# A change to a kernel

A Trainium2 kernel in raw Bass. Each change is traced through the code before it is run; then its result is given, and at the end why.

## The inputs

From the reference program:

~~~python
kernel_name = 'mk_lm_tower_d1_tok_ids768_r4_43e9fb'
~~~

The reference program's inputs, by name, type and shape:

~~~text
x: int32 [64, 128]
L0_tok_weight: float32 [50257, 192]
L0_attn_gate1: float32 []
L0_attn_in_proj_w: float32 [1030, 192]
L0_attn_conv_w: float32 [640, 4]
L0_attn_conv_b: float32 [640]
L0_attn_dt_bias: float32 [6]
L0_attn_A_log: float32 [6]
L0_attn_D: float32 [6]
L0_attn_norm_w: float32 [384]
L0_attn_out_proj_w: float32 [192, 384]
L0_ffn_Wsc: float32 [192, 4]
L0_ffn_bsc: float32 [4]
L0_ffn_W1c: float32 [4, 192, 768]
L0_ffn_b1c: float32 [4, 768]
L0_ffn_W2c: float32 [4, 768, 192]
L0_ffn_b2c: float32 [4, 192]
L0_ffn_Wsu: float32 [192, 4]
L0_ffn_bsu: float32 [4]
L0_ffn_W1u: float32 [4, 192, 768]
L0_ffn_b1u: float32 [4, 768]
L0_ffn_W2u: float32 [4, 768, 192]
L0_ffn_b2u: float32 [4, 192]
~~~

## The kernel

This version passes the check below. Parts that the changes do not touch are left out, as marked.

~~~python
from contextlib import ExitStack
import concourse.bass as bass
from concourse import mybir
F32 = mybir.dt.float32
I32 = mybir.dt.int32
BF16 = mybir.dt.bfloat16
ALU = mybir.AluOpType
ACT = mybir.ActivationFunctionType
AX = mybir.AxisListType
ds = bass.ds
P = 128
SEQS, L = 64, 128
NT = SEQS * L
D = 192
DB = D - P
GS = 4
NG = SEQS // GS
GL = GS * L
INNER, STATE, TAPS, HD = 384, 128, 4, 64
HEADS = INNER // HD
XBC = INNER + 2 * STATE
XT, ZT = XBC // P, INNER // P
PROJ = 2 * INNER + 2 * STATE + HEADS
F = 768
FC = F // P
FH = F // 2
NE = 4
CAP = NT // NE
LIST = NT
NLIST = NE * LIST + P
DUMMY = NT
UT = 4
TL = UT * P
TT = (NT // TL + NE, (NT - CAP) // TL + NE)
TS = NT // TL
BITS = 28
SEARCH = BITS // UT
LISTING = SEARCH + 2
CREDIT = 1
MAGIC = 12582912.0
QMAX, QEPS, LNEPS = 127.0, 1e-8, 1e-5
NO_SLOT = 40000.0
STEPS = dict(quant=4, clip=4, tap=10, dt0=1, soft=12, ssd=4, h1=2, pick1=2, pick2=11, find=6)
def wait(eng, sem, value):
    if not (isinstance(value, int) and value <= 0):
        eng.wait_ge(sem, value)
def wait_apart(eng, sem, value, marks):
    if not (isinstance(value, int) and value <= 0):
        eng.wait_ge(sem, value)
        if not isinstance(value, int):
            eng.sem_inc(marks, 1)
class Chain:
    def __init__(self, eng, sem, turn, steps):
        self.eng, self.sem, self.base, self.steps, self.n = eng, sem, turn * steps, steps, 0
    def __call__(self, ins, marks=None):
        self.n += 1
        ins.then_inc(self.sem, 1)
        if marks is None:
            self.eng.wait_ge(self.sem, self.base + self.n)
        else:
            wait_apart(self.eng, self.sem, self.base + self.n, marks)
    def end(self):
        assert self.n == self.steps, (self.n, self.steps)
def stages(i, u):
    it = 4 * i + u
    return [it - k if not isinstance(it, int) or 0 <= it - k < NG else None for k in range(5)]
def earlier(i, u, k):
    return 2 * i + (u - k) // 2
def pipeline(eng, body):
    for u in range(4):
        body(0, u)
    with eng.Fori(1, NG // 4) as i:
        for u in range(4):
            body(i, u)
    for u in range(4):
        body(NG // 4, u)
def build(nc, A, out):
    with ExitStack() as ctx:
        def sb(name, shape, dt=F32, c=ctx):
            return c.enter_context(nc.sbuf_tensor(name, shape, dt))
        def sem(name):
            return ctx.enter_context(nc.semaphore(name))
        def bank(name):
            return ctx.enter_context(nc.psum_tensor(name, [P, 512], F32))
        hr_dram = nc.dram_tensor("hr_dram", [NT + P, 2 * D], F32, kind="Internal").ap()
        list_c = nc.dram_tensor("list_c", [NLIST, 1], I32, kind="Internal").ap()
        list_u = nc.dram_tensor("list_u", [NLIST, 1], I32, kind="Internal").ap()
# ... lines 88 to 91 left out
        lt = sb("lt", [P, P])
        gt = sb("gt", [P, P])
        neghalf = sb("neghalf", [P, GS])
        fill = sb("fill", [P, NLIST // P], I32)
        zrow = sb("zrow", [P, 2 * D])
        tok = sb("tok", [P, SEQS], I32)
        xids = sb("xids", [P, SEQS + GS], I32)
        w4 = sb("w4", [P, NE])
        conf = sb("conf", [P, SEQS])
        ohc = sb("ohc", [P, SEQS, NE])
        ohu = sb("ohu", [P, SEQS, NE])
        acc = sb("acc", [P, GS + 1, NE])
        w1a = sb("w1a", [P, NE * F])
        w1b = sb("w1b", [P, NE * FH])
        w2s = sb("w2s", [P, NE * FC * D])
        b1s, b2s = sb("b1s", [P, NE * FC]), sb("b2s", [P, NE * D])
        turn_of = [sb(f"turn_of{m}", [1, 2, TT[m] + 1], I32) for m in range(2)]
        turns_n = [sb(f"turns_n{m}", [1, 1], I32) for m in range(2)]
        lst = sb("lst", [1, 4, NE])
        trow = sb("trow", [1, 4, TT[0] + 1])
        slot_u = sb("slot_u", [P, SEQS], I32)
        iota = sb("iota", [1, TT[0] + 1])
        base_e = sb("base_e", [1, NE])
        a = ctx.enter_context(ExitStack())
        win_a, win_b = sb("win_a", [P, PROJ], c=a), sb("win_b", [DB, PROJ], c=a)
        cw, cb = sb("cw", [P, XT, TAPS], c=a), sb("cb", [P, XT], c=a)
        wo = sb("wo", [P, ZT, D], c=a)
        nw, dskip = sb("nw", [P, ZT], c=a), sb("dskip", [P, ZT], c=a)
        dtb, nega = sb("dtb", [P, HEADS], c=a), sb("nega", [P, HEADS], c=a)
        gate = sb("gate", [P, 1], c=a)
        wr_a, wr_b, rb = sb("wr_a", [P, 2 * NE], c=a), sb("wr_b", [DB, 2 * NE], c=a), sb("rb", [P, 2 * NE], c=a)
        gidx = sb("gidx", [P, 2, GS], I32, c=a)
        gath = sb("gath", [P, 2, GS, D], c=a)
        h0 = sb("h0", [P, GS, D], c=a)
        xn = sb("xn", [P, GS, D], c=a)
        hx = sb("hx", [P, 4, GS, D], c=a)
        q1 = sb("q1", [P, 3, GS], c=a)
        st1, mv1 = sb("st1", [P, GS, 6], c=a), sb("mv1", [P, GS, 2], c=a)
        ve1, rstd1 = sb("ve1", [P, 2, GS], c=a), sb("rstd1", [P, 2, GS], c=a)
        xt_a, xt_b = sb("xt_a", [P, 2, GL], c=a), sb("xt_b", [DB, 2, GL], c=a)
        xbc = sb("xbc", [P, 2, XT, GL], c=a)
        zs = sb("zs", [P, 2, ZT, GL], c=a)
        dtr, dab, dtu = (sb(n, [P, 2, GS, HEADS], c=a) for n in ("dtr", "dab", "dtu"))
        dts, dta = sb("dts", [P, 2, GS, HEADS], c=a), sb("dta", [P, 2, GS, HEADS], c=a)
        sp1, sp2, sp3 = (sb(n, [P, GS, HEADS], c=a) for n in ("sp1", "sp2", "sp3"))
        seg_l = sb("seg_l", [P, 2, HEADS, P], c=a)
        dec = sb("dec", [P, 2, HEADS, P], c=a)
        mix = sb("mix", [P, 2, HEADS, P], c=a)
        cbm = sb("cbm", [P, P], c=a)
        xd = sb("xd", [P, 2, INNER], c=a)
        ybuf = sb("ybuf", [P, 2, ZT, GL], c=a)
        ysq = sb("ysq", [P, ZT, GL], c=a)
        ms, rs = sb("ms", [P, GS], c=a), sb("rs", [P, GS], c=a)
        hr = sb("hr", [P, 2, GS, 2 * D], c=a)
        st2, mv2 = sb("st2", [P, GS, 6], c=a), sb("mv2", [P, GS, 2], c=a)
        ve2, rstd2, nm2 = (sb(n, [P, GS], c=a) for n in ("ve2", "rstd2", "nm2"))
        x2t_a, x2t_b = sb("x2t_a", [P, GL], c=a), sb("x2t_b", [DB, GL], c=a)
        lg, dl, el, pk = (sb(n, [P, GS, 2, NE], c=a) for n in ("lg", "dl", "el", "pk"))
        oh = sb("oh", [P, GS, 2, NE], c=a)
        m8, e8, s8 = (sb(n, [P, GS, 2], c=a) for n in ("m8", "e8", "s8"))
        dst = sb("dst", [P, GS, NE], c=a)
        dest = sb("dest", [P, GS], c=a)
        desti, toki = sb("desti", [P, 2, GS], I32, c=a), sb("toki", [P, 2, GS], I32, c=a)
        a.close()
# ... lines 156 to 172 left out
        NC = NE * SEQS + NE
        cnt_a, cnt_b, ones_b, lt_b = (sb(n, [P, w], BF16) for n, w in (("cnt_a", NC), ("cnt_b", NC), ("ones_b", P), ("lt_b", P)))
        ht = sb("ht", [P, 2, F])
        osb = sb("osb", [P, UT, D])
        tp, mm0, mm1, sg0, sg1, cx, yb, misc = (bank(n) for n in ("tp", "mm0", "mm1", "sg0", "sg1", "cx", "yb", "misc"))
        mm = [mm0, mm1]
        hid, outp = ((mm0, mm1), (sg0, sg1)), (cx, yb)
        DTC, SQC, RTC, PFC, OUTC = 0, 32, 64, 96, 128
# ... lines 181 to 184 left out
        s_ve, s_rstd, s_xn, s_hx = sem("var1"), sem("rstd1_s"), sem("xn_s"), sem("hx_s")
        s_tr1, s_xt = sem("transposed1"), sem("xt_s")
        s_mm, s_ci, s_cv, s_xbc, s_z = sem("projected"), sem("conv_started"), sem("conv_done"), sem("xbc_s"), sem("z_s")
        s_zc = sem("z_copied")
        s_nm2, s_nr2 = sem("mean_times_rstd"), sem("shift2_s")
        s_dtp, s_dab, s_u, s_dt = sem("dt_projected"), sem("dt_abs"), sem("dt_exp"), sem("dt_s")
        s_sl, s_sg, s_e, s_cx, s_xd, s_m, s_yp, s_yd, s_y2 = (sem(n) for n in (
            "seg_left", "seg_sums", "decays", "cb_and_x", "xd_s", "mixed", "y_product", "y_read", "y_gated"))
        s_sq, s_sqa, s_ssq, s_ms, s_rs, s_o, s_h1, s_ve2, s_rstd2, s_xn2 = (sem(n) for n in (
            "y_squared", "y_squares_added", "y_sums", "mean_square", "rms", "out_product", "h1_s", "var2", "rstd2_s", "xn2_s"))
        s_tr2, s_x2t, s_rt, s_d, s_el, s_oh, s_pf, s_dest = (sem(n) for n in (
            "transposed2", "x2t_s", "routers", "logits", "router_exp", "one_hot", "prefixes", "dest_s"))
        s_st = [sem(f"stored{p}") for p in range(2)]
        s_sc = [sem(f"listed{p}") for p in range(2)]
        c_pool, c_sqa = sem("pool_chain"), sem("chain_squares")
        ch = {n: sem(f"chain_{n}") for n in STEPS}
        s_cmp, s_cnt, s_tab, s_slot = sem("compared"), sem("counted"), sem("tiles_listed"), sem("slots_found")
        s_s4 = sem("slot_copied")
        s_scd = sem("listed")
        s_su = [sem(f"listed_u{p}") for p in range(2)]
        s_dts, s_free = sem("dt_values"), sem("stage_a_done")
        marks_dve, marks_pe, marks_pool, marks_act, marks_sp = (
            sem(f"marks_{n}") for n in ("dve", "pe", "pool", "act", "sp"))
        c_setup, c_find = sem("chain_setup"), sem("chain_lists")
        block = ctx.enter_context(nc.Block())
        hr_by_seq = hr_dram[0:NT, :].rearrange("(b l) c -> l b c", l=L)
        n_wa = 16 * 16
        n_w = 16 * (2 + 4 * NE)
        def of_both(name):
            return [sem(f"{name}{m}") for m in range(2)]
        f_w, f_c, f_t, f_x, f_m1, f_ge, f_m2, f_r, f_o = (of_both(n) for n in (
            "turn_weights", "tile_ids_copied",
            "tile_transposed", "tile_x", "tile_hidden_product", "tile_gelu", "tile_out_product", "tile_rest", "tile_out"))
        f_id, f_g, f_s = ([[sem(f"{n}{m}_{u}") for u in range(UT)] for m in range(2)]
                          for n in ("tile_ids", "tile_gathered", "tile_scattered"))
        s_first = sem("first_mixture_done")
        def turn(i, body):
            for u in range(UT):
                body(i, u, i * UT + u)
        def turns(eng, m, body, start=1):
            n = 2 + eng.value_load(turns_n[m][0:1, 0:1], min_val=0, max_val=TT[m] - 2)
            with eng.Fori(start, TT[m]) as i:
                with eng.If(i < n):
                    turn(i, body)
            return n
        def load_biases(eng, to, names, done):
            for dst_, name in zip(to, names):
                eng.dma_start(dst_[:, :], A[name]).then_inc(done, 16)
        def load_expert(eng, e, to, names, done):
            w1a_, w1b_, w2_ = to
            w1, w2 = (A[n] for n in names)
            eng.dma_start(w1a_[:, ds(e * F, F)], w1[ds(e, 1), 0:P, :].rearrange("e p f -> p (e f)")).then_inc(done, 16)
            for n in range(2):
                eng.dma_start(w1b_[n * DB:(n + 1) * DB, ds(e * FH, FH)],
                              w1[ds(e, 1), P:D, n * FH:(n + 1) * FH].rearrange("e p f -> p (e f)")).then_inc(done, 16)
            eng.dma_start(w2_[:, ds(e * FC * D, FC * D)].rearrange("p (c n) -> p c n", c=FC),
                          w2[ds(e, 1), :, :].rearrange("e (c p) n -> p (e c) n", p=P)).then_inc(done, 16)
        def experts_sp(sp, m):
            sp.wait_ge(s_tab, m + 1)
            if m == 0:
                sp.wait_ge(s_fill, 48)
                for p in range(2):
                    sp.wait_ge(s_sc[p], 64 * (NG // 2))
            else:
                for p in range(2):
                    sp.wait_ge(s_su[p], 64 * (NG // 2))
                sp.wait_ge(s_first, 1)
            lists = (list_c, list_u)[m]
            def body(i, u, t):
                row = sp.value_load(turn_of[m][0:1, 0, ds(i, 1)], min_val=0, max_val=NLIST - TL)
                wait_apart(sp, f_c[m], UT * (i - 1) + u + 1, marks_sp)
                wait_apart(sp, f_g[m][u], 16 * (m + 1) * i, marks_sp)
                sp.dma_start(ids[:, u, :], lists[ds(row + u * P, P), :]).then_inc(f_id[m][u], 16)
            turn(0, body)
            turns(sp, m, body)
        @block.sync
        def _(sp):
            sp.dma_start(xids[:, 0:SEQS], A["x_t"]).then_inc(s_ids, 16)
            for dst_, src in (
                (win_a[:, :], A["w_in"][0:P, :]), (win_b[:, :], A["w_in"][P:D, :]),
                (cw[:, :, :], A["conv_w"].rearrange("(m p) k -> p m k", p=P)),
                (cb[:, :], A["conv_b"]),
                (dtb[:, :], A["dt_bias"]), (nega[:, :], A["a_log"]), (dskip[:, :], A["d_skip"]),
                (nw[:, :], A["norm_w"]), (gate[:, :], A["gate"]),
                (wo[:, :, :], A["w_out"].rearrange("(m p) n -> p m n", p=P)),
                (wr_a[:, :], A["w_route"][0:P, :]), (wr_b[:, :], A["w_route"][P:D, :]), (rb[:, :], A["b_route"]),
                (w4[:, :], A["w4"]), (iota[:, :], A["iota"]), (base_e[:, :], A["base_e"]),
            ):
                sp.dma_start(dst_, src).then_inc(s_wa, 16)
            sp.wait_ge(s_const, 1)
            for lst_ in (list_c, list_u):
                sp.dma_start(lst_.rearrange("(p n) o -> p (n o)", p=P), fill[:, :]).then_inc(s_fill, 16)
            sp.dma_start(hr_dram[NT:NT + P, :], zrow[:, :]).then_inc(s_fill, 16)
            sp.wait_ge(s_xn, 1)
            load_biases(sp, (b1s, b2s), ("b1c", "b2c"), s_wc)
            for e in range(NE):
                load_expert(sp, e, (w1a, w1b, w2s), ("w1c", "w2c"), s_wc)
            def body(i, u):
                g = stages(i, u)[3]
                if g is not None:
                    sp.wait_ge(s_xn2, g + 1)
                    sp.dma_start(hr_by_seq[:, ds(GS * g, GS), :], hr[:, (u + 1) % 2, :, :]).then_inc(s_st[(u + 1) % 2], 16)
            pipeline(sp, body)
            experts_sp(sp, 0)
            experts_sp(sp, 1)
        @block.gpsimd
        def _(pool):
            chain = [0]
            def link(ins):
                chain[0] += 1
                ins.then_inc(c_pool, 1)
                pool.wait_ge(c_pool, chain[0])
# ... lines 297 to 315 left out
            def gather(g, u):
                p = u % 2
                wait_apart(pool, s_ve, g - 1, marks_pool)
                nc.gpsimd.tensor_copy(gidx[:, p, :], xids[:, ds(GS * g, GS)]).then_inc(s_idx, 1)
                wait_apart(pool, s_idx, g + 1, marks_pool)
                for j in range(GS):
                    nc.gpsimd.indirect_dma_start(
                        out=gath[:, p, j, :], out_offset=None, in_=A["table"][:, :],
                        in_offset=bass.IndirectOffsetOnAxis(ap=gidx[:, p, j:j + 1], axis=0)).then_inc(s_gath[p], 16)
            def body(i, u):
                g1, g2, g3, g4, g5 = stages(i, u)
                def seg_left(g, p, j):
                    wait_apart(pool, s_dt, g + 1, marks_pool)
                    wait_apart(pool, s_sg, GS * g + j - 1, marks_pool)
                    nc.gpsimd.tensor_tensor(seg_l[:, j % 2, :, :], le[:, :].unsqueeze(1).broadcast_to([P, HEADS, P]),
                                            dta[:, p, j, :].unsqueeze(2).broadcast_to([P, HEADS, P]),
                                            ALU.mult).then_inc(s_sl, 1)
                def gate_y(j):
                    if g3 is None:
                        return
                    p, js = u % 2, slice(j * L, (j + 1) * L)
                    if j == 0:
                        wait_apart(pool, s_z, g3 + 1, marks_pool)
                        wait_apart(pool, s_zc, ZT * (g3 + 1), marks_pool)
                    wait_apart(pool, s_yd, GS * g3 + j + 1, marks_pool)
                    nc.gpsimd.tensor_tensor(ybuf[:, p, :, js], ybuf[:, p, :, js], zs[:, p, :, js], ALU.mult).then_inc(s_y2, 1)
                if g4 is not None:
                    wait_apart(pool, s_sq, g4 + 1, marks_pool)
# ... lines 344 to 397 left out
            pipeline(pool, body)
            def list_dropped(i, p, half):
                g = 2 * i + p
                if half == 0:
                    wait_apart(pool, s_su[p], 64 * i, marks_pool)
                    nc.gpsimd.tensor_copy(slot4[:, p, :], slot_u[:, ds(GS * g, GS)])
                    nc.gpsimd.tensor_copy(tok4[:, p, :], tok[:, ds(GS * g, GS)]).then_inc(s_s4, 1)
                    wait_apart(pool, s_s4, g + 1, marks_pool)
                for j in range(GS // 2 * half, GS // 2 * (half + 1)):
                    nc.gpsimd.indirect_dma_start(
                        out=list_u[:, :], out_offset=bass.IndirectOffsetOnAxis(ap=slot4[:, p, j:j + 1], axis=0),
                        in_=tok4[:, p, j:j + 1], in_offset=None,
                        bounds_check=NE * LIST - 1, oob_is_err=False).then_inc(s_su[p], 16)
            def experts(m):
                def gather_tile(i, u, t):
                    wait_apart(pool, f_id[m][u], 16 * (i + 1), marks_pool)
                    wait_apart(pool, f_r[m], t - UT + 1, marks_pool)
                    wait_apart(pool, f_t[m], t - UT + 1, marks_pool)
                    nc.gpsimd.indirect_dma_start(
                        out=xg[:, u, :], out_offset=None, in_=hr_dram[:, :],
                        in_offset=bass.IndirectOffsetOnAxis(ap=ids[:, u, :], axis=0)).then_inc(f_g[m][u], 16)
                    if m == 1:
                        nc.gpsimd.indirect_dma_start(
                            out=og[:, u, :], out_offset=None, in_=out_rows,
                            in_offset=bass.IndirectOffsetOnAxis(ap=ids[:, u, :], axis=0),
                            bounds_check=NT - 1, oob_is_err=False).then_inc(f_g[m][u], 16)
                def scatter_tile(u, t):
                    wait_apart(pool, f_o[m], t + 1, marks_pool)
                    wait_apart(pool, f_c[m], t + 1, marks_pool)
                    nc.gpsimd.indirect_dma_start(
                        out=out_rows, out_offset=bass.IndirectOffsetOnAxis(ap=ids_s[:, u, :], axis=0),
                        in_=osb[:, u, :], in_offset=None, bounds_check=NT - 1, oob_is_err=False).then_inc(f_s[m][u], 16)
                def keep_numbers(u, t, i):
                    wait_apart(pool, f_s[m][u], 16 * i, marks_pool)
                    nc.gpsimd.tensor_copy(ids_s[:, u, :], ids[:, u, :]).then_inc(f_c[m], 1)
                def body(i, u, t, between=None):
                    if not (isinstance(t, int) and t < 1):
                        keep_numbers((u - 1) % UT, t - 1, i if u else i - 1)
                    gather_tile(i, u, t)
                    if between is not None:
                        between()
                    if not (isinstance(t, int) and t < UT):
                        scatter_tile(u, t - UT)
                def listing_turn(i):
                    for u in range(UT):
                        body(i, u, i * UT + u, lambda: list_dropped(i - LISTING, u // 2, u % 2))
                turn(0, body)
                turn(1, body)
                if m == 0:
# ... lines 447 to 453 left out
                    for g in range(TS - LISTING, NG // 2):
                        for k in range(4):
                            list_dropped(g, k // 2, k % 2)
                else:
                    n = turns(pool, m, body, 2)
                keep_numbers(UT - 1, UT * n - 1, n - 1)
# ... lines 460 to 470 left out
        def _(act):
            act.wait_ge(s_wa, n_wa)
            nc.scalar.activation(nega[:, :], nega[:, :], ACT.Exp).then_inc(s_pe_, 1)
            nc.scalar.activation(gate[:, :], gate[:, :], ACT.Exp, scale=-1.0).then_inc(s_sig, 1)
            def body(i, u):
                g1, g2, g3, g4, g5 = stages(i, u)
                def decays(j):
                    if g3 is None:
                        return
                    act.wait_ge(s_sg, GS * g3 + j + 1)
                    wait(act, s_m, GS * g3 + j - 1)
                    nc.scalar.activation(dec[:, j % 2, 0:3, :], sg0[:, 0:3 * P].rearrange("p (h s) -> p h s", h=3), ACT.Exp)
                    nc.scalar.activation(dec[:, j % 2, 3:6, :], sg1[:, 0:3 * P].rearrange("p (h s) -> p h s", h=3),
                                         ACT.Exp).then_inc(s_e, 1)
                def start(m):
# ... lines 486 to 488 left out
                    if m == 0:
                        wait(act, s_y2, GS * (g2 - 1))
                    act.wait_ge(s_mm, (XT + ZT) * g2 + m + 1)
                    if m < XT:
                        nc.scalar.activation(xbc[:, p, m, :], mm[m % 2][:, :], ACT.Identity, bias=cb[:, m:m + 1],
                                             scale=cw[:, m, TAPS - 1:TAPS]).then_inc(s_ci, 1)
                    elif m == XT:
                        nc.scalar.copy(zs[:, p, m - XT, :], mm[m % 2][:, :]).then_inc(s_zc, 1)
                    else:
                        nc.scalar.activation(zs[:, p, m - XT, :], mm[m % 2][:, :], ACT.Silu).then_inc(s_zc, 1)
                def silus():
                    if g2 is None:
                        return
                    p = (u + 1) % 2
                    act.wait_ge(s_cv, XT * (g2 + 1))
                    nc.scalar.activation(xbc[:, p, :, :], xbc[:, p, :, :], ACT.Silu).then_inc(s_xbc, 1)
                    act.wait_ge(s_zc, ZT * g2 + 1)
                    nc.scalar.activation(zs[:, p, 0, :], zs[:, p, 0, :], ACT.Silu).then_inc(s_z, 1)
                def from_tp(g, k, half):
                    rows = (P, DB)[half]
                    if g is None:
                        return
                    if k == 2:
                        act.wait_ge(s_tr2, 2 * g + half + 1)
                        wait(act, s_rt, CREDIT + g)
                        nc.scalar.copy((x2t_a, x2t_b)[half][:, :], tp[0:rows, :]).then_inc(s_x2t, 1)
                    else:
                        act.wait_ge(s_tr1, 2 * g + half + 1)
                        wait(act, s_mm, (XT + ZT) * (g - 1))
                        nc.scalar.copy((xt_a, xt_b)[half][:, u % 2, :], tp[0:rows, :]).then_inc(s_xt, 1)
                decays(0)
                if g2 is not None:
                    act.wait_ge(s_dab, g2 + 1)
                    nc.scalar.activation(dtu[:, (u + 1) % 2, :, :], dab[:, (u + 1) % 2, :, :], ACT.Exp,
                                         scale=-1.0).then_inc(s_u, 1)
                start(0)
                from_tp(g5, 2, 0)
                from_tp(g5, 2, 1)
                if g4 is not None:
                    act.wait_ge(s_y2, GS * (g4 + 1))
                    wait(act, s_ssq, g4)
                    nc.scalar.activation(ysq[:, :, :], ybuf[:, (u + 1) % 2, :, :], ACT.Square).then_inc(s_sq, 1)
                start(1)
                decays(1)
                start(2)
                start(3)
                decays(2)
                start(4)
                if g5 is not None:
                    act.wait_ge(s_d, CREDIT + g5 + 1)
                    wait(act, s_oh, CREDIT + g5)
                    nc.scalar.activation(el[:, :, :, :], dl[:, :, :, :], ACT.Exp).then_inc(s_el, 1)
                start(5)
                decays(3)
# ... lines 543 to 555 left out
            def experts(m):
                b1_ = (b1s, b1s_u)[m]
                def copy_x(T, u):
                    act.wait_ge(f_t[m], T + 1)
                    wait(act, f_m1[m], T - 1)
                    nc.scalar.copy(fx_a[:, u % 2, :], tp[:, 0:P])
                    for n in range(2):
                        last = nc.scalar.copy(fx_b[n * DB:(n + 1) * DB, u % 2, :], tp[0:DB, P:2 * P])
                    last.then_inc(f_x[m], 1)
                def gelus(T, u, e):
                    wait(act, f_m2[m], T - 1)
                    wait_apart(act, f_m1[m], T + 1, marks_act)
                    for k in range(FC):
                        c = k % 3
                        last = nc.scalar.activation(ht[:, u % 2, k * P:(k + 1) * P], hid[u % 2][k // 3][:, c * P:(c + 1) * P],
                                                    ACT.Gelu, bias=b1_[:, ds(e * FC + k, 1)])
                    last.then_inc(f_ge[m], 1)
                def body(i, u, t):
                    if not (isinstance(t, int) and t == 0):
                        e = act.value_load(turn_of[m][0:1, 1, ds(i if u else i - 1, 1)], min_val=0, max_val=NE - 1)
                    copy_x(t, u)
                    if not (isinstance(t, int) and t == 0):
                        gelus(t - 1, (u - 1) % UT, e)
                turn(0, body)
                if m == 0:
                    load_biases(act, (b1s_u, b2s_u), ("b1u", "b2u"), s_wu)
                    with act.Fori(1, NE + 1) as i:
                        turn(i, body)
                        load_expert(act, i - 1, (w1a_u, w1b_u, w2s_u), ("w1u", "w2u"), s_wu)
                n = turns(act, m, body, NE + 1 if m == 0 else 1)
                e = act.value_load(turn_of[m][0:1, 1, ds(n - 1, 1)], min_val=0, max_val=NE - 1)
                gelus(UT * n - 1, UT - 1, e)
            act.wait_ge(s_free, 1)
# ... lines 589 to 596 left out
        def _(pe):
            mmul = nc.tensor.matmul
            pe.wait_ge(s_const, 1)
            pe.wait_ge(s_wa, n_wa)
            pe.wait_ge(s_prep, 1)
            def body(i, u):
                g1, g2, g3, g4, g5 = stages(i, u)
                def cap(v):
                    return min(v, NG) if isinstance(v, int) else v
                def seg(j):
                    if g3 is None:
                        return
                    pe.wait_ge(s_sl, GS * g3 + j + 1)
                    wait(pe, s_e, GS * g3 + j)
                    for b, bank_ in enumerate((sg0, sg1)):
                        last = mmul(bank_[:, 0:3 * P], gt[:, :], seg_l[:, j % 2, 3 * b:3 * b + 3, :], start=True, stop=True)
                    last.then_inc(s_sg, 1)
                def cbx(j):
                    if g3 is None:
                        return
                    p, js = u % 2, slice(j * L, (j + 1) * L)
                    pe.wait_ge(s_xbc, g3 + 1)
                    wait(pe, s_xd, GS * g3 + j)
                    mmul(cx[:, 0:P], xbc[:, p, ZT, js], xbc[:, p, ZT + 1, js], start=True, stop=True)
                    for c in range(ZT):
                        last = nc.tensor.transpose(cx[:, (c + 1) * P:(c + 2) * P], xbc[:, p, c, js], ident[:, :])
                    last.then_inc(s_cx, 1)
                def y(j):
                    if g3 is None:
                        return
                    pe.wait_ge(s_m, GS * g3 + j + 1)
                    wait(pe, s_yd, GS * g3 + j)
                    for h in range(HEADS):
                        r = (h % 2) * HD
                        last = mmul(yb[r:r + HD, (h // 2) * P:(h // 2 + 1) * P], xd[:, j % 2, h * HD:(h + 1) * HD],
                                    mix[:, j % 2, h, :], start=True, stop=True)
                    last.then_inc(s_yp, 1)
                def dt():
                    if g2 is None:
                        return
                    p = (u + 1) % 2
                    pe.wait_ge(s_xt, 2 * (g2 + 1))
                    wait(pe, s_dab, g2)
                    wait(pe, s_h1, 2 * (g2 - 2))
                    if not (isinstance(g2, int) and g2 < 4):
                        pe.wait_ge(s_dest, CREDIT + g2 - 3)
                    for j in range(GS):
                        o = misc[:, DTC + j * HEADS:DTC + (j + 1) * HEADS]
                        js = slice(j * L, (j + 1) * L)
                        mmul(o, xt_a[:, p, js], win_a[:, PROJ - HEADS:PROJ], start=True, stop=False)
                        last = mmul(o, xt_b[:, p, js], win_b[:, PROJ - HEADS:PROJ], start=False, stop=True)
                    last.then_inc(s_dtp, 1)
                def project(m):
                    if g2 is None:
                        return
                    p = (u + 1) % 2
                    if m < 2:
                        wait(pe, s_zc, ZT * (g2 - 1) + m + 2)
                    elif m - 2 < XT:
                        pe.wait_ge(s_cv, XT * g2 + m - 1)
                    else:
                        pe.wait_ge(s_zc, ZT * g2 + m - 1 - XT)
                    c0 = INNER + m * P if m < XT else (m - XT) * P
                    mmul(mm[m % 2][:, :], win_a[:, c0:c0 + P], xt_a[:, p, :], start=True, stop=False)
                    mmul(mm[m % 2][:, :], win_b[:, c0:c0 + P], xt_b[:, p, :], start=False, stop=True).then_inc(s_mm, 1)
                def sums():
                    if g4 is None:
                        return
                    pe.wait_ge(s_sqa, g4 + 1)
                    wait(pe, s_ms, g4)
                    wait(pe, s_dab, cap(g4 + 2))
                    wait(pe, s_h1, 2 * g4)
                    if not (isinstance(g4, int) and g4 == 0):
                        pe.wait_ge(s_dest, CREDIT + g4 - 1)
                    for j in range(GS):
                        last = mmul(misc[:, SQC + j:SQC + j + 1], ysq[:, 0, j * L:(j + 1) * L], ones[:, 0:1],
                                    start=True, stop=True)
                    last.then_inc(s_ssq, 1)
                def out_product(q):
                    if g4 is None:
                        return
                    wait(pe, s_h1, 2 * g4 + q)
                    if q == 0:
                        pe.wait_ge(s_ms, g4 + 1)
                        wait(pe, s_d, CREDIT + g4)
                    for j in range(2):
                        for c in range(ZT):
                            last = mmul(misc[:, OUTC + j * D:OUTC + (j + 1) * D],
                                        ybuf[:, (u + 1) % 2, c, (2 * q + j) * L:(2 * q + j + 1) * L],
                                        wo[:, c, :], start=(c == 0), stop=(c == ZT - 1))
                    last.then_inc(s_o, 1)
                def to_tp(g, k, half):
                    if g is None:
                        return
                    rows, c0 = (P, DB)[half], half * P
                    if half == 0:
                        pe.wait_ge((s_xn, s_xn2)[k - 1], g + 1)
                        if k == 2:
                            wait(pe, s_x2t, CREDIT + 2 * g)
                            wait(pe, s_xt, 2 * (min(g + 4, NG) if isinstance(g, int) else g + 4))
                        else:
                            wait(pe, s_xt, 2 * g)
                            wait(pe, s_x2t, CREDIT + 2 * (g - 3))
                    else:
                        wait_apart(pe, (s_xt, s_x2t)[k - 1], (0, CREDIT)[k - 1] + 2 * g + 1, marks_pe)
                    for j in range(GS):
                        src = xn[:, j, c0:c0 + rows] if k == 1 else hr[:, u % 2, j, D + c0:D + c0 + rows]
                        last = nc.tensor.transpose(tp[0:rows, j * L:(j + 1) * L], src, ident[:, :])
                    last.then_inc((s_tr1, s_tr2)[k - 1], 1)
                def routers():
                    if g5 is None:
                        return
                    pe.wait_ge(s_x2t, CREDIT + 2 * g5 + 2)
                    wait(pe, s_d, CREDIT + g5)
                    wait(pe, s_dab, cap(g5 + 3))
                    wait(pe, s_ms, cap(g5 + 2))
                    wait(pe, s_h1, 2 * cap(g5 + 1))
                    wait(pe, s_dest, CREDIT + g5)
                    for j in range(GS):
                        o = misc[:, RTC + j * 2 * NE:RTC + (j + 1) * 2 * NE]
                        mmul(o, x2t_a[:, j * L:(j + 1) * L], wr_a[:, :], start=True, stop=False)
                        last = mmul(o, x2t_b[:, j * L:(j + 1) * L], wr_b[:, :], start=False, stop=True)
                    last.then_inc(s_rt, 1)
                def prefixes():
                    if g5 is None:
                        return
                    pe.wait_ge(s_oh, CREDIT + g5 + 1)
                    wait(pe, s_dest, CREDIT + g5)
                    wait(pe, s_h1, 2 * cap(g5 + 2))
                    mmul(misc[:, PFC:PFC + GS * NE], lt[:, :], oh[:, :, 0, :], start=True, stop=False)
                    mmul(misc[:, PFC:PFC + GS * NE], ones[:, :], acc[:, 0:GS, :], start=False, stop=True).then_inc(s_pf, 1)
                seg(0)
                dt()
                project(0)
                to_tp(g5, 2, 0)
                cbx(0)
                to_tp(g5, 2, 1)
                project(1)
                seg(1)
                y(0)
                sums()
                project(2)
                cbx(1)
                routers()
                project(3)
                seg(2)
                y(1)
                project(4)
                cbx(2)
                out_product(0)
                project(5)
                seg(3)
                y(2)
                project(6)
                out_product(1)
                cbx(3)
                to_tp(g1, 1, 0)
                project(7)
                to_tp(g1, 1, 1)
                prefixes()
                y(3)
            pipeline(pe, body)
            pe.wait_ge(s_cmp, 1)
            mmul(yb[:, 0:NE], ones[:, :], acc[:, 0, :], start=True, stop=True).then_inc(s_cnt, 1)
            def experts(m):
                w2_ = (w2s, w2s_u)[m]
                def transpose_x(i, u, T):
                    pe.wait_ge(f_g[m][u], 16 * (m + 1) * (i + 1))
                    wait(pe, f_x[m], T)
                    nc.tensor.transpose(tp[:, 0:P], xg[:, u, D:D + P], ident[:, :])
                    nc.tensor.transpose(tp[0:DB, P:2 * P], xg[:, u, D + P:2 * D], ident[:, :]).then_inc(f_t[m], 1)
                def hidden_product(i, u, T):
                    if u == 0:
# ... lines 770 to 772 left out
                    for c in range(3):
                        for n in range(2):
                            mmul(hid[u % 2][n][:, c * P:(c + 1) * P], w1a_t[:, (3 * n + c) * P:(3 * n + c + 1) * P],
                                 fx_a[:, u % 2, :], start=True, stop=False)
                        for n in range(2):
                            r = slice(n * DB, (n + 1) * DB)
                            last = mmul(hid[u % 2][n][:, c * P:(c + 1) * P], w1b_t[r, c * P:(c + 1) * P],
                                        fx_b[r, u % 2, :], start=False, stop=True)
                    last.then_inc(f_m1[m], 1)
                def out_product(i, u, T):
                    e = pe.value_load(turn_of[m][0:1, 1, ds(i, 1)], min_val=0, max_val=NE - 1)
                    pe.wait_ge(f_ge[m], T + 1)
                    wait(pe, f_o[m], T - 1)
                    for k in range(FC):
                        last = mmul(outp[u % 2][:, 0:D], ht[:, u % 2, k * P:(k + 1) * P],
                                    w2_[:, ds(e * (FC * D) + k * D, D)], start=(k == 0), stop=(k == FC - 1))
                    last.then_inc(f_m2[m], 1)
                    if m == 0:
                        count(T)
                def count(T):
                    pe.wait_ge(s_cmp, T + 2)
                    mmul(misc[:, 0:NC], ones_b[:, :], cnt_a[:, :], start=True, stop=False)
                    mmul(misc[:, 0:NC], lt_b[:, :], cnt_b[:, :], start=False, stop=True).then_inc(s_cnt, 1)
                def body(i, u, t):
                    transpose_x(i, u, t)
                    if not (isinstance(t, int) and t < 1):
                        hidden_product(i if u else i - 1, (u - 1) % UT, t - 1)
                    if not (isinstance(t, int) and t < 2):
                        out_product(i if u > 1 else i - 1, (u - 2) % UT, t - 2)
                turn(0, body)
                n = turns(pe, m, body)
# ... lines 804 to 814 left out
        def _(dve):
# ... lines 816 to 818 left out
            def link(ins):
                n_setup[0] += 1
                ins.then_inc(c_setup, 1)
                dve.wait_ge(c_setup, n_setup[0])
# ... lines 823 to 830 left out
            def norm_stats(x, st, mv, ve, link):
                for j in range(GS):
                    last = v.bn_stats(st[:, j, :], x(j))
                link(last, marks_dve)
                for j in range(GS):
                    last = v.bn_aggr(mv[:, j, :], st[:, j, :])
                link(last)
                return ts(ve, mv[:, :, 1], LNEPS, None, ALU.add)
            def quantise(g, u, turn_):
                p, link = u % 2, Chain(dve, ch["quant"], g, STEPS["quant"])
                dve.wait_ge(s_gath[p], 64 * (turn_ + 1))
                link(v.tensor_reduce(q1[:, 0, :], gath[:, p, :, :], AX.X, ALU.max, apply_absolute_value=True))
                link(ts(q1[:, 1, :], q1[:, 0, :], 1.0 / QMAX, QEPS, ALU.mult, ALU.max))
                link(v.reciprocal(q1[:, 2, :], q1[:, 1, :]))
                wait(dve, s_hx, g)
                for j in range(GS):
                    last = ts(h0[:, j, :], gath[:, p, j, :], q1[:, 2, j:j + 1], MAGIC, ALU.mult, ALU.add)
                link(last)
                link.end()
            quantise(0, 0, 0)
            def body(i, u):
                g1, g2, g3, g4, g5 = stages(i, u)
                chains = {n: Chain(dve, ch[n], g, STEPS[n]) for n, g in (
                    ("clip", g1), ("dt0", g2), ("tap", g2), ("soft", g2), ("ssd", g3), ("h1", g4),
                    ("pick1", g5), ("pick2", g5)) if g is not None}
                r8 = lambda t_: t_[:, :, :, :].rearrange("p j r e -> p (j r) e")
                b8 = lambda t_: t_[:, :, :].rearrange("p j r -> p (j r)").unsqueeze(2).broadcast_to([P, GS * 2, NE])
                def clip():
# ... lines 859 to 864 left out
                    link(last)
                    norm_stats(lambda j: h0[:, j, :], st1, mv1, ve1[:, p, :], link).then_inc(s_ve, 1)
                    link.end()
                    if isinstance(g1, int) and g1 == 0:
# ... lines 869 to 873 left out
                def steps_abs():
                    if g2 is None:
                        return
                    p, link = (u + 1) % 2, chains["dt0"]
                    dve.wait_ge(s_dtp, g2 + 1)
                    link(tt(dtr[:, p, :, :], misc[:, DTC:DTC + GS * HEADS].rearrange("p (j h) -> p j h", j=GS),
                            dtb[:, :].unsqueeze(1).broadcast_to([P, GS, HEADS]), ALU.add))
                    link.end()
                    x_ = dtr[:, p, :, :].rearrange("p j h -> p (j h)")
                    stt(out=dab[:, p, :, :].rearrange("p j h -> p (j h)"), in0=x_, scalar=-1.0, in1=x_,
                        op0=ALU.mult, op1=ALU.max).then_inc(s_dab, 1)
                def steps_softplus():
# ... lines 886 to 889 left out
                    U, DTR, DTS = flat(dtu[:, p, :, :]), flat(dtr[:, p, :, :]), flat(dts[:, p, :, :])
# ... lines 891 to 907 left out
                def conv(m):
                    if g2 is None:
                        return
                    p, link = (u + 1) % 2, chains["tap"]
                    dve.wait_ge(s_ci, XT * g2 + m + 1)
                    src = mm[m % 2][:, :].rearrange("p (j t) -> p j t", j=GS)
                    dst_ = xbc[:, p, m, :].rearrange("p (j t) -> p j t", j=GS)
# ... lines 915 to 921 left out
                def weights(j):
# ... lines 923 to 929 left out
                    tt(xd[:, j % 2, :].rearrange("p (h n) -> p h n", h=HEADS),
                       cx[:, P:4 * P].rearrange("p (h n) -> p h n", h=HEADS),
                       dts[:, p, j, :].unsqueeze(2).broadcast_to([P, HEADS, HD]), ALU.mult).then_inc(s_xd, 1)
                    dve.wait_ge(s_e, GS * g3 + j + 1)
                    tt(mix[:, j % 2, :, :], dec[:, j % 2, :, :], cbm[:, :].unsqueeze(1).broadcast_to([P, HEADS, P]),
                       ALU.mult).then_inc(s_m, 1)
                def y(j):
                    if g3 is None:
                        return
                    p, js = u % 2, slice(j * L, (j + 1) * L)
                    if j == 0:
                        wait(dve, s_o, 2 * (g3 - 1))
                    dve.wait_ge(s_yp, GS * g3 + j + 1)
                    for c in range(ZT):
                        last = stt(out=ybuf[:, p, c, js], in0=xbc[:, p, c, js], scalar=dskip[:, c:c + 1],
                                   in1=yb[:, c * P:(c + 1) * P], op0=ALU.mult, op1=ALU.add)
                    last.then_inc(s_yd, 1)
                def mean_square():
                    if g4 is None:
                        return
                    dve.wait_ge(s_ssq, g4 + 1)
                    ts(ms[:, :], misc[:, SQC:SQC + GS], 1.0 / INNER, LNEPS, ALU.mult, ALU.add).then_inc(s_ms, 1)
                def residual(q):
                    if g4 is None:
# ... lines 954 to 965 left out
                def stats2():
                    if g4 is None:
                        return
                    dve.wait_ge(s_h1, 2 * g4 + 2)
                    norm_stats(lambda j: hr[:, (u + 1) % 2, j, 0:D], st2, mv2, ve2[:, :], chains["h1"]).then_inc(s_ve2, 1)
                    chains["h1"].end()
                def logits():
                    if g5 is None:
                        return
                    link = chains["pick1"]
                    dve.wait_ge(s_rt, CREDIT + g5 + 1)
                    wait(dve, s_el, CREDIT + g5)
                    link(tt(lg[:, :, :, :].rearrange("p j r e -> p j (r e)"),
                            misc[:, RTC:RTC + GS * 2 * NE].rearrange("p (j n) -> p j n", j=GS),
                            rb[:, :].unsqueeze(1).broadcast_to([P, GS, 2 * NE]), ALU.add))
                    link(v.tensor_reduce(m8[:, :, :], lg[:, :, :, :], AX.X, ALU.max))
                    tt(r8(dl), r8(lg), b8(m8), ALU.subtract).then_inc(s_d, 1)
                    link.end()
# ... lines 984 to 1004 left out
                def places():
# ... lines 1006 to 1015 left out
                    v.tensor_copy(desti[:, p, :], dest[:, :])
                    v.tensor_copy(toki[:, p, :], tok[:, ds(GS * g5, GS)]).then_inc(s_dest, 1)
                steps_abs()
                conv(0)
# ... lines 1020 to 1047 left out
            def link(ins):
                nf[0] += 1
                ins.then_inc(c_find, 1)
                dve.wait_ge(c_find, nf[0])
# ... lines 1052 to 1082 left out
            def turn_weights(m, i):
                w1a_, w1b_ = ((w1a, w1b), (w1a_u, w1b_u))[m]
                e = dve.value_load(turn_of[m][0:1, 1, ds(i, 1)], min_val=0, max_val=NE - 1)
                wait(dve, f_m1[m], UT * i)
                v.tensor_copy(w1a_t[:, :], w1a_[:, ds(e * F, F)])
                v.tensor_copy(w1b_t[:, :], w1b_[:, ds(e * FH, FH)]).then_inc(f_w[m], 1)
            dve.wait_ge(s_tab, 1)
            dve.wait_ge(s_wc, n_w)
# ... lines 1091 to 1108 left out
            def search(t):
                link = Chain(dve, ch["find"], t, STEPS["find"])
                dve.wait_ge(s_cnt, t + 2)
                link(v.tensor_reduce(tot[:, :], counts, AX.X, ALU.add))
                link(ts(tot[:, :], tot[:, :], float(CAP), None, ALU.is_ge))
                link(tt(tot[:, :], tot[:, :], step[:, :], ALU.mult))
                link(tt(thr[:, :], thr[:, :], tot[:, :], ALU.add))
                link(ts(step[:, :], step[:, :], 0.5, None, ALU.mult))
                link(tt(cand[:, :], thr[:, :], step[:, :], ALU.add))
                link.end()
                tt(cnt(cnt_a), key[:, :, :], eb(cand), ALU.is_ge).then_inc(s_cmp, 1)
            def above():
                dve.wait_ge(s_cnt, BITS + 2)
                tt(cmp_[:, :, :], key[:, :, :], eb(thr), ALU.is_gt)
                link(tt(eqk[:, :, :], key[:, :, :], eb(thr), ALU.is_equal))
                v.tensor_copy(cnt(cnt_a), cmp_[:, :, :]).then_inc(s_cmp, 1)
            def at_threshold():
                dve.wait_ge(s_cnt, BITS + 3)
                link(v.tensor_reduce(tot[:, :], counts, AX.X, ALU.add))
                link(ts(need[:, :], tot[:, :], -1.0, float(CAP), ALU.mult, ALU.add))
                for e in range(NE):
                    last = v.tensor_tensor_scan(out=scn[:, e, :], data0=eqk[:, e, :], data1=zero[:, :], initial=0.0,
                                                op0=ALU.add, op1=ALU.add)
                link(last)
                v.tensor_copy(cnt(cnt_b), eqk[:, :, :])
                tt(cnt(cnt_a), scn[:, :, :], eqk[:, :, :], ALU.subtract).then_inc(s_cmp, 1)
# ... lines 1135 to 1150 left out
            def slots():
                dve.wait_ge(s_cnt, BITS + 5)
                link(tt(tmp[:, :, :], counts, cmp_[:, :, :], ALU.mult))
                link(v.tensor_reduce(slotf[:, :], tmp[:, :, :].rearrange("p e b -> p b e"), AX.X, ALU.add))
                link(ts(drop[:, :], drop[:, :], -NO_SLOT, NO_SLOT, ALU.mult, ALU.add))
                link(tt(slotf[:, :], slotf[:, :], drop[:, :], ALU.add))
                v.tensor_copy(slot_u[:, :], slotf[:, :]).then_inc(s_slot, 1)
                turn_table(1, misc[0:1, NE * SEQS:NC])
                dve.sem_inc(s_cmp, 1)
            def experts(m):
                b2_ = (b2s, b2s_u)[m]
                def body(i, u, t):
                    rest = xg[:, u, 0:D] if m == 0 else og[:, u, :]
                    e = dve.value_load(turn_of[m][0:1, 1, ds(i, 1)], min_val=0, max_val=NE - 1)
                    dve.wait_ge(f_g[m][u], 16 * (m + 1) * (i + 1))
                    wait(dve, f_s[m][u], 16 * i)
                    tt(osb[:, u, :], rest, b2_[:, ds(e * D, D)], ALU.add).then_inc(f_r[m], 1)
                    if u == 2:
                        turn_weights(m, i + 1)
                    dve.wait_ge(f_r[m], t + 1)
                    dve.wait_ge(f_m2[m], t + 1)
                    tt(osb[:, u, :], outp[u % 2][:, 0:D], osb[:, u, :], ALU.add).then_inc(f_o[m], 1)
                def searching(i, u, t):
                    body(i, u, t)
                    search(t)
                def ranking(i, u, t):
                    body(i, u, t)
                    (above, at_threshold, dropped, slots)[u]()
                def passing(i, u, t):
                    body(i, u, t)
                    dve.sem_inc(s_cmp, 1)
# ... lines 1182 to 1197 left out
_INS = ["x_t", "table", "w_in", "conv_w", "conv_b", "dt_bias", "a_log", "d_skip", "norm_w", "gate", "w_out",
        "w_route", "b_route", "w4", "iota", "base_e", "w1c", "w2c", "b1c", "b2c", "w1u", "w2u", "b1u", "b2u"]
def kernel(x, L0_tok_weight, L0_attn_gate1, L0_attn_in_proj_w, L0_attn_conv_w, L0_attn_conv_b, L0_attn_dt_bias,
# ... lines 1201 to 1204 left out
    from concourse.bass_utils import run_bass_kernel_spmd as run
    def rows(v):
        return np.broadcast_to(np.asarray(v).reshape(1, -1), (P, np.asarray(v).size))
    def by_part(b):
        return np.asarray(b).reshape(NE * FC, P).T
# ... lines 1210 to 1224 left out
    for name in _INS:
        arrays[f"in_{name}_dram"] = np.ascontiguousarray(a[name])
        args[name] = nc.dram_tensor(f"in_{name}_dram", arrays[f"in_{name}_dram"].shape,
                                    mybir.dt.from_np(arrays[f"in_{name}_dram"].dtype), kind="ExternalInput").ap()
    out = nc.dram_tensor("out_0_dram", (SEQS, L, D), F32, kind="ExternalOutput").ap()
# ... lines 1230 to 1233 left out
~~~

## The check

Each version is built for the chip and then run in the instruction-level simulator with its race detector on. The run must end, and the outputs must be finite and agree with the reference within bounds. A version can fail by a data race, a semaphore race, a deadlock, NaN or inf, wrong values, a read of memory that it has not written, or a refusal by the build. The simulator fills memory that was never written with NaN and refuses most reads of bytes that still belong to an earlier tile. The race detector takes semaphore waits and drains, with what follows from them, as order. Queue order serves between TensorE's matmuls and transposes, except in the row-tile case below; on another engine it does not order a compute instruction's write after an earlier compute instruction's read, whatever the distance. It also counts as data races, when nothing orders them, two engines on one PSUM bank and 32-partition quadrant, reads included; two matmuls from different row tiles of one tiling mode into one bank and quadrant; and two Pool instructions in which different Q7 cores both read or both write the same 16 partitions, the cores being counted from each operand's start partition. A wait on an engine's compute instruction covers its earlier compute instructions. Most reads of SBUF or PSUM bytes last written under another tensor's name are refused, padding included.

## Change 1, to the kernel above

~~~diff
--- before.py
+++ after.py
@@ -113,7 +113,7 @@
         iota = sb("iota", [1, TT[0] + 1])
         base_e = sb("base_e", [1, NE])
         a = ctx.enter_context(ExitStack())
-        win_a, win_b = sb("win_a", [P, PROJ], c=a), sb("win_b", [DB, PROJ], c=a)
+        win_a, win_b = sb("win_a", [P, PROJ], c=a), sb("win_b", [P, PROJ], c=a)
         cw, cb = sb("cw", [P, XT, TAPS], c=a), sb("cb", [P, XT], c=a)
         wo = sb("wo", [P, ZT, D], c=a)
         nw, dskip = sb("nw", [P, ZT], c=a), sb("dskip", [P, ZT], c=a)
@@ -128,7 +128,7 @@
         q1 = sb("q1", [P, 3, GS], c=a)
         st1, mv1 = sb("st1", [P, GS, 6], c=a), sb("mv1", [P, GS, 2], c=a)
         ve1, rstd1 = sb("ve1", [P, 2, GS], c=a), sb("rstd1", [P, 2, GS], c=a)
-        xt_a, xt_b = sb("xt_a", [P, 2, GL], c=a), sb("xt_b", [DB, 2, GL], c=a)
+        xt_a, xt_b = sb("xt_a", [P, 2, GL], c=a), sb("xt_b", [P, 2, GL], c=a)
         xbc = sb("xbc", [P, 2, XT, GL], c=a)
         zs = sb("zs", [P, 2, ZT, GL], c=a)
         dtr, dab, dtu = (sb(n, [P, 2, GS, HEADS], c=a) for n in ("dtr", "dab", "dtu"))
@@ -208,7 +208,7 @@
         c_setup, c_find = sem("chain_setup"), sem("chain_lists")
         block = ctx.enter_context(nc.Block())
         hr_by_seq = hr_dram[0:NT, :].rearrange("(b l) c -> l b c", l=L)
-        n_wa = 16 * 16
+        n_wa = 16 * 17
         n_w = 16 * (2 + 4 * NE)
         def of_both(name):
             return [sem(f"{name}{m}") for m in range(2)]
@@ -261,7 +261,7 @@
         def _(sp):
             sp.dma_start(xids[:, 0:SEQS], A["x_t"]).then_inc(s_ids, 16)
             for dst_, src in (
-                (win_a[:, :], A["w_in"][0:P, :]), (win_b[:, :], A["w_in"][P:D, :]),
+                (win_a[:, :], A["w_in"][0:P, :]), (win_b[0:DB, :], A["w_in"][P:D, :]), (win_b[DB:P, :], A["w_in"][P:D, :]),
                 (cw[:, :, :], A["conv_w"].rearrange("(m p) k -> p m k", p=P)),
                 (cb[:, :], A["conv_b"]),
                 (dtb[:, :], A["dt_bias"]), (nega[:, :], A["a_log"]), (dskip[:, :], A["d_skip"]),
@@ -515,7 +515,9 @@
                     else:
                         act.wait_ge(s_tr1, 2 * g + half + 1)
                         wait(act, s_mm, (XT + ZT) * (g - 1))
-                        nc.scalar.copy((xt_a, xt_b)[half][:, u % 2, :], tp[0:rows, :]).then_inc(s_xt, 1)
+                        for r in ((0,), (0, DB))[half]:
+                            last = nc.scalar.copy((xt_a, xt_b)[half][r:r + rows, u % 2, :], tp[0:rows, :])
+                        last.then_inc(s_xt, 1)
                 decays(0)
                 if g2 is not None:
                     act.wait_ge(s_dab, g2 + 1)
@@ -644,7 +646,7 @@
                         o = misc[:, DTC + j * HEADS:DTC + (j + 1) * HEADS]
                         js = slice(j * L, (j + 1) * L)
                         mmul(o, xt_a[:, p, js], win_a[:, PROJ - HEADS:PROJ], start=True, stop=False)
-                        last = mmul(o, xt_b[:, p, js], win_b[:, PROJ - HEADS:PROJ], start=False, stop=True)
+                        last = mmul(o, xt_b[0:DB, p, js], win_b[0:DB, PROJ - HEADS:PROJ], start=False, stop=True)
                     last.then_inc(s_dtp, 1)
                 def project(m):
                     if g2 is None:
@@ -656,9 +658,12 @@
                         pe.wait_ge(s_cv, XT * g2 + m - 1)
                     else:
                         pe.wait_ge(s_zc, ZT * g2 + m - 1 - XT)
-                    c0 = INNER + m * P if m < XT else (m - XT) * P
-                    mmul(mm[m % 2][:, :], win_a[:, c0:c0 + P], xt_a[:, p, :], start=True, stop=False)
-                    mmul(mm[m % 2][:, :], win_b[:, c0:c0 + P], xt_b[:, p, :], start=False, stop=True).then_inc(s_mm, 1)
+                    column = lambda k: INNER + k * P if k < XT else (k - XT) * P
+                    mmul(mm[m % 2][:, :], win_a[:, ds(column(m), P)], xt_a[:, p, :], start=True, stop=False)
+                    if m % 2 == 1:
+                        for k in (m - 1, m):
+                            r = slice(k % 2 * DB, k % 2 * DB + DB)
+                            mmul(mm[k % 2][:, :], win_b[r, ds(column(k), P)], xt_b[r, p, :], start=False, stop=True).then_inc(s_mm, 1)
                 def sums():
                     if g4 is None:
                         return
~~~

### Trace

1. The diff, hunk by hunk.
   - `win_b` goes from [64, PROJ] to [128, PROJ].
   - `xt_b` goes from [64, 2, 512] to [128, 2, 512].
   - `n_wa` goes from 256 to 272.
   - The weight list gains a second load of `w_in[P:D]` into `win_b[DB:P]`.
   - `from_tp` for k=1, half 1 makes two ScalarE copies, to partitions 0-63 and 64-127 of `xt_b`, with one `s_xt` increment.
   - `dt` names rows `0:DB` explicitly; its output is bank `misc`.
   - `project(m)` issues the `win_a` matmul for each m. The `win_b` matmuls and the `s_mm` increments of both m-1 and m are issued only at odd m. Banks are `mm0` and `mm1`.

2. Sizes and load counts. Does the wider allocation cost space? A tensor with fewer partitions already reserves its bytes on all 128, so bytes per partition do not change. The old list has win_a, win_b, cw, cb, dtb, nega, dskip, nw, gate, wo, wr_a, wr_b, rb, w4, iota and base_e, which is 16. One more makes 17, and 16*17 = 272 matches `n_wa`. PE waits `pe.wait_ge(s_wa, n_wa)`, so both halves of `win_b` have landed before use.

3. The copies. Is a copy from `tp[0:64]` to partitions 64-127 legal? Source and destination each start on a quadrant boundary with 64 rows, the form `copy_x` already has for `fx_b`. The increment sits on the second copy, and a wait on it covers the first. Overwriting `xt_b[:, u % 2]` waits for `s_mm >= 8*(g-1)`, meaning all projections through group g-2, the last user of that slot. `dt` of g-2 was issued before those projections on PE, and a wait on a later matmul covers earlier ones. Nothing is exposed.

4. Row tiles. `win_b[0:64]` with `xt_b[0:64]` starts at row 0, and `[64:128]` with `[64:128]` starts at row 64; operands agree in each matmul. Do two row tiles of one mode meet in one bank? k even always writes `mm0` from rows 0-63, and k odd always writes `mm1` from rows 64-127. The other matmuls into these banks are full K=128 ones. Rows 64-127 never write `mm0`, and rows 0-63 never write `mm1`. The `misc` matmuls with 64 rows (`dt`, `routers`) all use rows 0-63. No conflict of banks follows.

5. Accumulation. `mm0` gets start=True at project(0), then its start=False partner waits until project(1). Does anything clear that bank in between? The calls between are `to_tp` (bank `tp`) and `cbx` (bank `cx`). For the later pairs they are `cx`, `misc`, and `tp`. The clearing of written bits is per bank and quadrant, so `mm0`'s partial sum stays. Column choice: m=0 gives 384, m=5 gives 0, m=7 gives 256, as in the old formula.

6. `s_mm` values. XT+ZT = 5+3 = 8. At m=1 the count goes from 8g to 8g+2, at m=7 to 8g+8. `start(m)` waits for 8g+m+1, so it still finds its bank complete, and the increments come from one engine in order. The count is consistent. What changes is when the odd-numbered values arrive: 8g+1 now appears only after everything PE runs between project(0) and project(1).

7. What lies between those two calls on PE? The printed order is `project(0)`, `to_tp(g5, 2, 0)`, `cbx(0)`, `to_tp(g5, 2, 1)`, `project(1)`. Does any of these wait on ScalarE work placed after `start(0)`? ScalarE's printed order is `decays(0)`, the exp of `dab`, `start(0)`, `from_tp(g5, 2, 0)`, `from_tp(g5, 2, 1)`. ScalarE executes its queue in order.

8. First trips. At it=0, g2 and g5 are None; projection does nothing. At it=1, g2=0, g3 and g5 are None, so PE goes from project(0) directly to project(1): `s_mm` reaches 2 and `start(0)` (needs 1) passes. At it=2, g3=0: `cbx(0)` waits `s_xbc >= 1` and `s_xd >= 0`. The first is group 0's silus; the placing of `silus()` in the body is not printed, but its result belongs to the previous trip. g5 is None at it=2 and it=3, so `to_tp(g5, ...)` returns.

9. Trip it=4, the first of the Fori (i=1, u=0): g2=3, g3=2, g5=0. PE runs `seg(0)`, `dt()`, then project(0), whose `win_a` matmul has no increment, so `s_mm` stays at 24 (8*3). Then `to_tp(0, 2, 0)` transposes and raises `s_tr2` to 1. `cbx(0)` follows. Then `to_tp(0, 2, 1)` runs `wait_apart(pe, (s_xt, s_x2t)[k - 1], (0, CREDIT)[k - 1] + 2 * g + 1, marks_pe)`, that is `s_x2t >= 2`.

10. Who gives `s_x2t` its second unit? The credit accounts for 1; its increment is in unprinted lines, but `routers` requires `CREDIT + 2 * g5 + 2` before reading both copies, which is sound only when the initial credit is exactly 1. The next unit is `nc.scalar.copy(... tp[0:rows, :]).then_inc(s_x2t, 1)` in `from_tp(g5, 2, 0)`. ScalarE reaches it only after `start(0)`.

11. Can `start(0)` pass? It runs `act.wait_ge(s_mm, (XT + ZT) * g2 + m + 1)`, which is `s_mm >= 25`. Only project(1) makes the count 25, and PE is held before project(1) by `s_x2t >= 2`. ScalarE waits for PE's `s_mm` 25; PE waits for ScalarE's `s_x2t` 2. No other engine increments either in the printed code. In the old code project(0) itself raised `s_mm` to 25, ahead of the PE wait. The cycle is closed, on every schedule.

12. The remaining pairs. Between project(2) and project(3) stand `cbx(1)` and `routers()`. The latter needs both x2t copies, which precede `start(1)` on ScalarE, so it adds no cycle. Between project(4) and project(5), `cbx(2)` needs `s_xd` from `weights(1)`, and VectorE's order of conv and weights is left out. Another cycle could exist there as early as it=2, which would be the same kind of failure. Between 6 and 7, `to_tp(g1, 1, 0)` needs `s_xt >= 2*g1`, from the previous trip's work.

13. Weighing. Data placement, row tiles, counts and bank use all hold, and groups before it=4 show no printed fault. The certain fault is the mutual wait at i=1, u=0: `start(0)` on `s_mm` 25 against `to_tp(g5, 2, 1)` on `s_x2t` 2. It does not depend on timing and is met before any output is written. The forecast is a deadlock.

Verdict before the run: it deadlocks (chance of passing: 3 in 100).

### Result

The version deadlocked.

~~~text
DeadlockException: Deadlock detected!
simulate(): machine quiescent with 7 timeline(s) still parked — deadlock:
  Core 0: ACT waits for PE, PE waits for ACT.
  The program has branches, so an instruction said to be still to come may never run.
  Core 0: ACT is stuck at I-2428 (Activation, kernel.py:493): projected (Sem118) is 24 and must be >= 25. PE I-4736 (Matmult, kernel.py:666) would add 1, but comes 7 instructions after I-4727, where PE is stuck; 39 more instructions would add to it.
  Core 0: PE is stuck at I-4727 (EventSemaphore, just before kernel.py:709): x2t_s (Sem150) is 1 and must be >= 2. ACT I-2439 (TensorCopy, kernel.py:514) would add 1, but comes 3 instructions after I-2428, where ACT is stuck; 15 more instructions would add to it.
  Core 0: SP is stuck at I-10689 (FusedRegOps, just before kernel.py:286): xn2_s (Sem148) is 1 and must be >= 2. ACT I-2524 (Activation, kernel.py:554) would add 1, but comes 52 instructions after I-2428, where ACT is stuck; 6 more instructions would add to it.
  Core 0: DVE is stuck at I-7740 (TensorScalarPtr, kernel.py:921): conv_started (Sem119) is 15 and must be >= 16. ACT I-2428 (Activation, kernel.py:493) would add 1, but ACT is stuck at it; 24 more instructions would add to it.
  Core 0: PL is stuck at I-696 (EventSemaphore, just before kernel.py:344): y_squared (Sem139) is 1 and must be >= 2. ACT I-2447 (Activation, kernel.py:532) would add 1, but comes 8 instructions after I-2428, where ACT is stuck; 6 more instructions would add to it.
~~~

## Trying a fix

Steps 9 to 11 found this fault: ACT at line 493 needs `projected` 25 and holds 24, PE before line 709 needs `x2t_s` 2 and holds 1. The repair must issue `project(1)` before `to_tp(g5, 2, 1)`. `routers()` and `out_product(0)` likewise hold back an even increment.

~~~diff
--- before.py
+++ after.py
@@ -736,6 +736,6 @@
                 to_tp(g5, 2, 0)
                 cbx(0)
+                project(1)
                 to_tp(g5, 2, 1)
-                project(1)
                 seg(1)
                 y(0)
@@ -743,12 +743,13 @@
                 project(2)
                 cbx(1)
+                project(3)
                 routers()
-                project(3)
                 seg(2)
                 y(1)
                 project(4)
                 cbx(2)
-                out_product(0)
+                out_product_first = out_product
                 project(5)
+                out_product_first(0)
                 seg(3)
                 y(2)
~~~

`project(1)` needs only the previous trip's `s_zc`, so `s_mm` reaches 25 before PE waits for `s_x2t`. The swaps also keep the waits of `routers()` and `out_product(0)` on `s_ms` and `s_d` out of the open pairs. The risk is VectorE's left-out order: `conv(1)` must precede `logits()`, and `conv(3)` must precede `residual(0)`. Both are likely, since their inputs come much earlier. No count, bank or space total changes. Chance of passing: 85 in 100.

The patched version passed the check.

The run confirms that the cycle is gone; the patched version was not run on a chip. Moving `project(1)` cures it, without undoing the change. "Must" was too strong: ScalarE's `from_tp(g5, 2, 0)` placed ahead of `start(0)` would also break this cycle, though that was not run. The other two swaps were not tested alone, and no run showed a cycle at `routers()` or `out_product(0)`, so "likewise" is unproven; they rest on guesses about VectorE's left-out order. `project(6)` still waits for `project(7)` past `out_product(1)`, `cbx(3)` and `to_tp(g1, 1, 0)`.

## Why change 1 failed

An engine meets its waits in program order, so an increment moved behind a wait must not be one that the wait's producer needs, directly or through other engines, before it can produce. ScalarE's copy stands behind `start(0)`, and `if m % 2 == 1:` put the increment that `start(0)` needs behind PE's wait for the copy. Before the change, `project(0)` raised `s_mm` itself, ahead of that wait.

A chip would be harmed too: the Trainium skill on debugging hangs lists an unsatisfiable set of semaphore waits as a cause, and this one depends on no timing. Not run on a chip.

The trace in hindsight. The forecast was right. Steps 9 to 11 decided it.

Step 4 is false in "The other matmuls into these banks are full K=128 ones": `hidden_product` also writes 64-row matmuls there, `w1b_t[r, ...]` into `hid[u % 2][n]`, rows 0-63 to `mm0` and 64-127 to `mm1`. That keeps the same pairing, so its conclusion stands.

Step 12 passed over `out_product(0)` between `project(4)` and `project(5)`, and `out_product(1)` and `cbx(3)` before `project(7)`. It also credits `to_tp(g1, 1, 0)` with `s_xt` alone, though that call waits for this trip's `s_xn` >= g1 + 1 and `s_x2t` >= `CREDIT + 2 * (g - 3)`. It gives `routers` only the x2t copies, though `wait(pe, s_ms, cap(g5 + 2))` needs this trip's `mean_square()`.

Its doubt about `cbx(2)` rested on the left-out order of VectorE's calls. `projected` at 24 shows that three whole groups went through, two of them with `cbx(2)` live, and the patched version keeps `cbx(2)` between `project(4)` and `project(5)`. The failing run stopped before `routers()` ran for its first group, so it says nothing of that call between `project(2)` and `project(3)`. `out_product(0)` did go through in its old place once, at it=3, where its wait on `s_d` asked for the credit alone; from it=4 on it asks for that trip's `logits()`. The patched version moves `routers()` and `out_product(0)` out of their pairs, so its pass does not settle whether they could have stayed.

Step 10 inferred the credit, whose increment is not printed, from the wait in `routers`; `x2t_s` at 1 agrees.

To carry over. When an increment is moved later in an engine's program, as when paired matmuls share one issue point, list every wait that engine now meets first and check whether its producer is queued, directly or through other engines, behind a wait for that same increment. Do so for each set of live pipeline stages: the filling trips, the first trip with all of them, and the draining trips.
